# A change to a kernel

A Trainium2 kernel in raw Bass. Each change is traced through the code before it is run; then its result is given, and at the end why.

## The inputs

The reference program's inputs, by name, type and shape:

~~~text
L0_attn_X: float32 [2, 2048, 512]
L0_attn_ln_g: float32 [512]
L0_attn_ln_b: float32 [512]
L0_attn_Wq: float32 [512, 512]
L0_attn_bq: float32 [512]
L0_attn_Wk: float32 [512, 512]
L0_attn_bk: float32 [512]
L0_attn_Wv: float32 [512, 512]
L0_attn_bv: float32 [512]
L0_attn_Wo: float32 [512, 512]
L0_attn_bo: float32 [512]
L0_ffn_gate_up_packed: int32 [2816, 64]
L0_ffn_gate_up_scales: float16 [4, 2816]
L0_ffn_down_packed: int32 [512, 176]
L0_ffn_down_scales: float16 [11, 512]
~~~

## The kernel

This version passes the check below. Parts that the changes do not touch are left out, as marked.

~~~python
import concourse.bass as bass
import concourse.mybir as mybir
F32 = mybir.dt.float32
F16 = mybir.dt.float16
BF16 = mybir.dt.bfloat16
I32 = mybir.dt.int32
U16 = mybir.dt.uint16
ALU = mybir.AluOpType
ACT = mybir.ActivationFunctionType
AX = mybir.AxisListType
B, S, D, H, DH = 2, 2048, 512, 16, 32
T = B * S
I = 1408
IC = I // 128
KC = D // 128
# ... lines 16 to 29 left out
XR0 = XB0 + 8192
# ... lines 31 to 34 left out
class Signal:
    def __init__(self, nc, name, step=1):
        self.sem, self.step, self.n, self.turn = nc.alloc_semaphore(name), step, 0, {}
    def up(self, key=None):
        self.n += self.step
        if key is not None:
            self.turn[key] = self.n
        return self.sem, self.step
    def at(self, key):
        return self.sem, self.turn.get(key, 0)
    def now(self):
        return self.sem, self.n
    def mark(self, key):
        self.turn[key] = self.n
# ... lines 49 to 52 left out
        if key not in self.place:
# ... lines 54 to 62 left out
    def wait_ge(self, sem, value):
        if self.e is not None:
            assert value > 0, sem.name
            if self.seen.get(sem.name, 0) < value:
                self.seen[sem.name] = value
                self.e.wait_ge(sem, value)
    def then_inc(self, sem, value):
        return self
    def matmul(self, *a, **k):
        return self.e.matmul(*a, **k) if self.e else self
    def transpose(self, *a, **k):
        return self.e.transpose(*a, **k) if self.e else self
    def activation(self, *a, **k):
        return self.e.activation(*a, **k) if self.e else self
    def tensor_tensor(self, *a, **k):
        return self.e.tensor_tensor(*a, **k) if self.e else self
    def tensor_scalar(self, *a, **k):
        return self.e.tensor_scalar(*a, **k) if self.e else self
# ... lines 81 to 98 left out
    def dma_start(self, *a, **k):
        return self.e.dma_start(*a, **k) if self.e else self
class Prog:
    def __init__(self, nc, a):
# ... lines 103 to 105 left out
        self.dg = nc.dram_tensor("dg", [IC, 128, 1024], F16).ap()
        self.dd = nc.dram_tensor("dd", [IC, 128, 2 * D], F16).ap()
        self.dk = nc.dram_tensor("dk", [32, 4 * S], F16).ap()
        bank = [nc.alloc_psum_tensor(f"ps{i}", [128, 512], F32) for i in range(2)]
        pair = [nc.alloc_psum_tensor(f"pp{i}", [128, 2, 512], F32) for i in range(3)]
        self.b = [bank[0][:, :], bank[1][:, :]] + [pair[i][:, n, :] for i in range(3) for n in range(2)]
# ... lines 112 to 115 left out
        self.set_signals = self.sign("const_set")
        self.V = self.sign("dve_step")
# ... lines 118 to 121 left out
    def at(self, shape, dt, off):
        self.nuid += 1
        return self.nc.alloc_sbuf_tensor_at(f"sb{self.nuid}", list(shape), dt, offset=BASE + off)
    def sign(self, name, step=1):
        s = Signal(self.nc, name, step)
        self.signals.append(s)
        return s
    def constants(self):
# ... lines 130 to 135 left out
        self.idf = take([128, 128], F32, 512)
        self.idh = take([128, 128], F16, 256)
        self.idb = take([128, 128], BF16, 256)
# ... lines 139 to 142 left out
        self.mv = take([128, 4, 2], F32, 32)
        self.rr = take([128, 8], F32, 32)
        self.rs, self.r4 = self.rr[:, 0:4], self.rr[:, 4:8]
# ... lines 146 to 156 left out
    def ffn_memory(self):
        self.wg = self.at([128, IC, KC, 2, 128], F16, WG0)
        self.wd = self.at([128, IC, 2, D], F16, WD0)
        self.x1 = [self.at([128, KC, 512], F16, X0 + 8192 * i) for i in range(2)]
        self.x2 = [self.at([128, KC, 512], F16, X0 + 8192 * i + 4096) for i in range(2)]
# ... lines 162 to 164 left out
        self.h1 = [self.at([128, 512], F16, H0 + 2048 * i) for i in range(3)]
        self.h2 = [self.at([128, 512], F16, H0 + 6144 + 2048 * i) for i in range(3)]
        self.sil = [self.at([128, 512], F32, H0 + 12288 + 2048 * i) for i in range(2)]
        self.h = [self.at([128, 512], F32, H0 + 16384 + 2048 * i) for i in range(2)]
        self.xb = [self.at([128, 512], F32, XB0 + 2048 * i) for i in range(4)]
        self.xr = [self.at([128, 512], F32, XR0 + 2048 * i) for i in range(4)]
        self.marks = self.at([32, 4, 512], F16, H0)
        self.rows = self.at([16, 128], F32, XR0 + 7168)
        o = X0 + 16384
# ... lines 174 to 179 stand in the diff
        self.qs = self.at([128, 4, 2, S], F16, QS0)
        self.ks = self.at([128, 4, 2, S], F16, C0)
        self.v = self.at([128, 16, D], F32, C0 + 32768)
        o = QS0 + 32768
        self.kp = [self.at([128, 4, S], F16, KP0), self.at([128, 4, S], F16, o)]
        self.qp = [self.at([128, 4, S], F16, o + 65536 - 49152 * i) for i in range(2)]
        self.avn = self.qs[:, :, :, :].rearrange("p g a s -> p g (a s)").bitcast(F32)
def rsqrt_dve(e, p, out, x, scale, eps, mult, w, done=None, key=None):
# ... lines 188 to 190 left out
    e.tensor_scalar(v, x, scale / mult ** 2, eps / mult ** 2, ALU.mult, ALU.add).then_inc(*V.up())
# ... lines 192 to 196 left out
    e.tensor_scalar(g.bitcast(I32), t.bitcast(I32), -1.0, float(0x5F3759DF), ALU.mult, ALU.add).then_inc(*V.up())
    yield
    for n in range(3):
        e.wait_ge(*V.now())
        e.tensor_tensor(t, g, g, ALU.mult).then_inc(*V.up())
        yield
        e.wait_ge(*V.now())
        e.scalar_tensor_tensor(t, t, -0.5, v, ALU.mult, ALU.mult).then_inc(*V.up())
        yield
        e.wait_ge(*V.now())
        e.scalar_tensor_tensor(out if n == 2 else g, t, 1.5, g, ALU.add, ALU.mult).then_inc(
            *(done.up(key) if done and n == 2 else V.up()))
        yield
def norm_dve(e, p, ready, done, key, scale=1.0, eps=1e-5):
    V = p.V
    st, mv, rs, w = p.st, p.mv, p.rs, p.w4
    for tb in range(4):
        e.wait_ge(*ready)
        e.bn_stats(st[:, tb, :], p.xb[tb][:, :]).then_inc(*V.up())
        yield
        e.wait_ge(*V.now())
        e.bn_aggr(mv[:, tb, :], st[:, tb, :]).then_inc(*V.up())
        yield
    yield from rsqrt_dve(e, p, rs[:, :], mv[:, :, 1], scale, eps, 1.0, w)
    e.wait_ge(*V.now())
    for tb in range(4):
        x = p.xb[tb][:, :]
        e.tensor_scalar(x, x, mv[:, tb, 0:1], rs[:, tb:tb + 1], ALU.subtract, ALU.mult).then_inc(*done.up((*key, tb)))
        yield
class Ffn:
    def __init__(self, p, ph):
        self.p, self.ph, self.deq = p, ph, ph == 0
# ... lines 229 to 233 left out
        n = f"f{ph}_"
        self.x_in, self.res_in, self.stored = (p.sign(n + x, 16) for x in ("x_in", "res_in", "stored"))
        self.normed, self.turned = p.sign(n + "normed"), p.sign(n + "turned")
        self.x1_made, self.x2_made = p.sign(n + "x1_made"), p.sign(n + "x2_made")
        self.gu_done, self.ev_act, self.ev_dve = (p.sign(n + x) for x in ("gu_done", "ev_act", "ev_dve"))
        self.added, self.silu_done, self.h_made = (p.sign(n + x) for x in ("added", "silu_done", "h_made"))
        self.h1_made, self.h2_made, self.down_done = (p.sign(n + x) for x in ("h1_made", "h2_made", "down_done"))
        self.y_copied, self.squared, self.x_out = (p.sign(n + x) for x in ("y_copied", "squared", "x_out"))
        self.rms_root, self.isd_root = p.sign(n + "rms_root"), p.sign(n + "isd_root")
        self.rooted = p.sign(n + "rooted")
        self.isd_made, self.rms_made, self.y_scaled = (p.sign(n + x) for x in ("isd_made", "rms_made", "y_scaled"))
        self.last_h, self.last_h2 = p.sign(n + "last_h"), p.sign(n + "last_h2")
        self.final_out = p.sign(n + "final_out")
        self.ring, self.Y = Ring(p.b[0:4]), p.b[4:8]
        if self.deq:
            self.pk_in, self.sc_in, self.vec_in, self.mk_out, self.w_out = (
                p.sign(n + x, 16) for x in ("pk_in", "sc_in", "vec_in", "mk_out", "w_out"))
            self.sc_wide, self.sc_turned, self.sc_kept = (p.sign(n + x) for x in ("sc_wide", "sc_turned", "sc_kept"))
            self.widened = p.sign(n + "widened")
            self.decoded, self.scaled, self.w_turned, self.w_kept, self.wl_kept = (
                p.sign(n + x) for x in ("decoded", "scaled", "w_turned", "w_kept", "wl_kept"))
            self.vec_turned, self.vec_kept = p.sign(n + "vec_turned"), p.sign(n + "vec_kept")
        else:
            self.w_in = [p.sign(f"{n}w_in{i}", 16) for i in range(IC)]
        self.plan = list(self.order())
    def order(self):
        deq, ph = self.deq, self.ph
        if deq:
# ... lines 262 to 278 stand in the diff
            for i in range(IC):
                n = tt * IC + i
                for c in range(KC):
                    for u in (1, 0):
# ... lines 283 to 288 stand in the diff
                        yield "h2", n - 1
                    d = 4 * n + c - LAG
                    if d >= 0:
                        yield "down", d // 4, d % 4
                    yield from slots.get((i, c), ())
                    if first and i + 1 < IC and c < 3:
                        yield "weight", 3 * (i + 1) + c
                    if first and c == 0 and i == 0:
                        yield "decode", 2, 99
                    if first and c >= 2 and i + 3 < IC:
                        yield "decode", i + 3, 4 if c < 3 else 99
                    if tt + 1 < NT:
                        if c == 1 and i >= IC - 4 and not first:
                            yield "turn", tt + 1, i - IC + 4
                        if i == IC - 1 and first:
                            yield "turn", tt + 1, c
# ... lines 305 to 313 left out
                if deq and tt in (2, 3) and i >= 3 and i - 3 + 8 * (tt - 2) < IC:
# ... lines 315 to 324 left out
    def norm_a(self, tt):
        return [("apply", tt, tb) for tb in range(4)]
# ... lines 327 to 340 left out
    def slots(self, tt):
# ... lines 342 to 352 left out
        def every(*chunks):
            return [(i, c) for i in chunks for c in range(KC)]
        if tt + 1 < NT:
            first = self.deq and tt == 0
            steps = self.norm_v(tt + 1)
            place(steps[:4], v(6, 7) if first else v(1, 2), (1, 1, 1, 1))
            if tt:
                place([("roots", tt)] * 18, every(4, 5), (3, 3, 3, 3, 3, 3, 0, 0))
            else:
                place(steps[4:], v(8, 9) if first else v(3, 4), (4, 2, 4, 3))
            place(self.norm_a(tt + 1), a(9, 9) if first else ((5, 3), (6, 1), (6, 2), (6, 3)), (2, 2) if first else (1, 1, 1, 1))
# ... lines 364 to 372 left out
        by = self.ev_act if c == 0 or (c == 1 and u == 1) else self.ev_dve
        return by.at((tt, i, c, u))
    def bank_free(self, key):
# ... lines 376 to 378 left out
        if what == "turn":
            return self.x2_made.at(tuple(at))
        i, part = divmod(at[0], 3)
        return self.w_kept.at(at[0]) if part < 2 else self.wl_kept.at(i)
    def acc_ready(self, n, c, u):
        tt, i = divmod(n, IC)
# ... lines 385 to 387 left out
def ffn_pe(e, p, f):
    ring = f.ring
    for what, *at in f.plan:
        if what == "scales":
            e.wait_ge(*p.set_signals.at("identity"))
            e.wait_ge(*f.sc_wide.at(1))
            for t in range(22):
                k = e.transpose(p.b[4][:, 4 * t:4 * t + 4], p.sc32[0:4, 128 * t:128 * t + 128], p.idf[0:4, 0:4])
            k.then_inc(*f.sc_turned.up(0))
            for t in range(4):
                k = e.transpose(p.b[5][:, 11 * t:11 * t + 11], p.sc32[0:11, 2816 + 128 * t:2944 + 128 * t],
                                p.idf[0:11, 0:11])
            k.then_inc(*f.sc_turned.up(1))
        elif what == "turn":
            tt, c = at
            bank, before = ring.take(("turn", tt, c))
            if before:
                e.wait_ge(*f.bank_free(before))
            elif f.ph == 1:
                e.wait_ge(*p.out.y_made.at((1, 8 + c)))
            for tb in range(4):
                e.wait_ge(*f.normed.at((tt, tb)))
                k = e.transpose(bank[:, 128 * tb:128 * tb + 128], p.xb[tb][:, 128 * c:128 * c + 128], p.idf[:, :])
            k.then_inc(*f.turned.up((tt, c)))
        elif what == "weight":
            i, part = divmod(at[0], 3)
            r = at[0] % 2
            bank, before = ring.take(("weight", at[0]))
# ... lines 416 to 423 stand in the diff
            e.wait_ge(*p.set_signals.at("identity"))
            e.transpose(p.b[7][:, 0:16], p.rows[:, :], p.idf[0:16, 0:16]).then_inc(*f.vec_turned.up(0))
        elif what == "group":
            tt, i, c, u = at
            bank, before = ring.take(("group", tt, i, c, u))
            if before:
                e.wait_ge(*f.bank_free(before))
            e.wait_ge(*f.x2_made.at((tt, c)))
            if f.deq:
# ... lines 433 to 435 left out
            w = p.wg[:, IC - 1 - i, c, u, :]
            e.matmul(bank, w, p.x1[tt % 2][:, c, :], start=True, stop=False)
            e.matmul(bank, w, p.x2[tt % 2][:, c, :], start=False, stop=True).then_inc(*f.gu_done.up((tt, i, c, u)))
        elif what == "down":
# ... lines 440 to 442 left out
            c = slice(128 * tb, 128 * tb + 128)
# ... lines 444 to 446 left out
            if i == 0 and tt == 0:
                e.wait_ge(*(f.vec_kept.at(0) if f.deq else p.out.y_made.at((1, 15))))
            if f.deq:
# ... lines 450 to 454 left out
            e.matmul(y, h2[:, c], p.wd[:, i, 0, :], start=False, stop=i == IC - 1).then_inc(*f.down_done.up((n, tb)))
def widen_act(e, p, f, m):
    i, part = divmod(m, 3)
    if part == 2:
        return
    o = 384 * (i % 2) + 128 * part
# ... lines 461 to 467 stand in the diff
    for what, *at in plan:
        if what == "scales":
            e.wait_ge(*f.sc_in.at("all"))
# ... lines 471 to 476 stand in the diff
            e.activation(p.sg[:, IC:2 * IC, :].rearrange("p a b -> p (a b)"), p.b[4][:, 44:88], ACT.Copy,
                         scale=1.0 / (XS * HS)).then_inc(*f.sc_kept.up(0))
            e.wait_ge(*f.sc_turned.at(1))
            e.activation(p.sd[:, :, :].rearrange("p a b -> p (a b)"), p.b[5][:, 0:44], ACT.Copy).then_inc(
                *f.sc_kept.up(1))
        elif what == "turn":
            tt, c = at
            e.wait_ge(*f.turned.at((tt, c)))
            if tt >= 2 and c == 0:
                e.wait_ge(*f.gu_done.at((tt - 2, IC - 1, KC - 1, 1)))
            e.activation(p.x1[tt % 2][:, c, :], f.ring.of(("turn", tt, c)), ACT.Copy, scale=XS).then_inc(
                *f.x1_made.up((tt, c)))
        elif what == "scaled":
            widen_act(e, p, f, at[0])
        elif what == "weight":
            i, part = divmod(at[0], 3)
# ... lines 493 to 499 stand in the diff
            if at[0] + 2 < 3 * IC:
                widen_act(e, p, f, at[0] + 2)
        elif what == "vectors":
            e.wait_ge(*f.mk_out.at("all"))
        elif what == "evac":
            tt, i, c, u = at
# ... lines 506 to 510 left out
            if f.deq:
                e.wait_ge(*f.sc_kept.at(0))
            if c == 0:
# ... lines 514 to 517 left out
                e.activation(p.acc[u][n % 3][:, :], f.ring.of(("group", *at)), ACT.Copy, scale=s).then_inc(
                    *f.ev_act.up((tt, i, c, u)))
            else:
                if n >= 2:
                    e.wait_ge(*f.added.at(n - 2))
                e.activation(p.tmp[n % 2][:, :], f.ring.of(("group", *at)), ACT.Copy, scale=s).then_inc(
# ... lines 524 to 535 left out
        elif what == "h1":
# ... lines 537 to 540 left out
            e.activation(p.h1[n % 3][:, :], p.h[n % 2][:, :], ACT.Copy).then_inc(*f.h1_made.up(n))
        elif what == "down":
            n, tb = at
            tt, i = divmod(n, IC)
            if i == IC - 1:
                e.wait_ge(*f.down_done.at((n, tb)))
                if f.final(tt):
                    e.wait_ge(*f.squared.now())
                    e.activation(p.junk[:, :], f.Y[tb], ACT.Square, accum_out=p.ss[:, tb:tb + 1]).then_inc(
                        *f.squared.up((tt, tb)))
                    continue
# ... lines 552 to 558 stand in the diff
            e.activation(x, x, ACT.Identity, scale=p.rs[:, tb:tb + 1], bias=p.w4[:, 0, tb:tb + 1]).then_inc(
                *f.normed.up((tt, tb)))
        elif what == "last" and at[0] < NT - 1:
            tt, tb = at
            y = p.ysb[tb][:, :]
            e.wait_ge(*(f.rms_root if tt < NT - 1 else f.rms_made).at(tt))
            e.activation(y, y, ACT.Copy, scale=p.r4[:, tb:tb + 1]).then_inc(*f.y_scaled.up((tt, tb)))
        elif what == "square" and not f.final(at[0]):
            tt, tb = at
            e.wait_ge(*f.y_copied.at((tt, tb)))
            if f.squared.n:
                e.wait_ge(*f.squared.now())
            e.activation(p.junk[:, :], p.ysb[tb][:, :], ACT.Square, accum_out=p.ss[:, tb:tb + 1]).then_inc(
                *f.squared.up((tt, tb)))
# ... lines 573 to 579 stand in the diff
    for m in range(4):
        sh = 9 - 4 * m
        e.tensor_scalar(p.vv[:, m, half], u, abs(sh), 0x1E00,
                        ALU.logical_shift_left if sh >= 0 else ALU.logical_shift_right,
                        ALU.bitwise_and).then_inc(*p.V.up(("bits", i, m)))
        yield
    v = p.vv[:, :, half]
    e.wait_ge(*p.V.at(("bits", i, 3)))
    e.tensor_scalar(v, v, 0x7000, None, ALU.add).then_inc(*p.V.up(("sign", i)))
    yield
    e.wait_ge(*p.V.at(("sign", i)))
    e.tensor_scalar(v, v, 0x8E00, None, ALU.bitwise_and).then_inc(*p.V.up())
    f.decoded.turn[i] = p.V.n
    yield
def ffn_dve(e, p, f, plan, gens):
    V = p.V
    for what, *at in plan:
        if what == "stat":
            tt, tb = at
            e.wait_ge(*f.x_in.at(tt))
            e.bn_stats(p.st[:, tb, :], p.xb[tb][:, :]).then_inc(*V.up())
            e.wait_ge(*V.now())
            e.bn_aggr(p.mv[:, tb, :], p.st[:, tb, :]).then_inc(*V.up(("mv", f.ph, tt)))
        elif what == "isd":
            tt = at[0]
# ... lines 605 to 610 stand in the diff
                gens["d", i] = decode_dve(e, p, f, i)
            for _ in range(k):
                next(gens["d", i], 0)
        elif what == "turn":
            tt, c = at
            e.wait_ge(*f.x1_made.at((tt, c)))
            if tt >= 2 and c == 0:
                e.wait_ge(*f.gu_done.at((tt - 2, IC - 1, KC - 1, 1)))
            e.scalar_tensor_tensor(p.x2[tt % 2][:, c, :], f.ring.of(("turn", tt, c)), XS, p.x1[tt % 2][:, c, :],
                                   ALU.mult, ALU.subtract).then_inc(*f.x2_made.up((tt, c)))
        elif what == "weight":
            i, part = divmod(at[0], 3)
            if part == 2:
                e.wait_ge(*f.w_kept.at(at[0]))
                e.tensor_tensor(p.wd[:, i, 1, :], f.ring.of(("weight", at[0])), p.wd[:, i, 0, :],
                                ALU.subtract).then_inc(*f.wl_kept.up(i))
        elif what == "vectors":
# ... lines 628 to 630 left out
            e.tensor_scalar(p.bias[:, 2, :], p.bias[:, 2, :], SC, None, ALU.mult).then_inc(*f.vec_kept.up(1))
            e.tensor_scalar(p.bias[:, 0:2, :], p.bias[:, 0:2, :], PS, None, ALU.mult).then_inc(*f.vec_kept.up(2))
        elif what == "evac":
# ... lines 634 to 639 left out
            if f.deq:
                e.wait_ge(*f.sc_kept.at(0))
            e.wait_ge(*f.acc_ready(n, c, u))
            e.scalar_tensor_tensor(a, f.ring.of(("group", *at)), p.sg[:, IC * u + i, c:c + 1], a, ALU.mult,
# ... lines 644 to 648 left out
        elif what == "silu":
            n = at[0]
            if f.deq and n < IC:
                gate_dve(e, p, f, n)
            elif n == NT * IC - 1:
# ... lines 654 to 656 left out
                e.tensor_tensor(p.h[n % 2][:, :], p.sil[n % 2][:, :], p.acc[1][n % 3][:, :], ALU.mult).then_inc(
                    *f.last_h.up(n))
        elif what == "h2" and at[0] == NT * IC - 1:
# ... lines 660 to 662 left out
            e.tensor_tensor(p.h2[n % 3][:, :], p.h[n % 2][:, :], p.h1[n % 3][:, :], ALU.subtract).then_inc(
                *f.last_h2.up(n))
        elif what == "last" and at[0] == NT - 1:
# ... lines 666 to 670 left out
            e.scalar_tensor_tensor(x, f.Y[tb] if f.ph else p.ysb[tb][:, :], p.r4[:, tb:tb + 1], x, ALU.mult, ALU.add).then_inc(
# ... lines 672 to 682 left out
def isd_dve(e, p, f, tt):
    yield from rsqrt_dve(e, p, p.rs[:, :], p.mv[:, :, 1], 1.0, 1e-5, 1.0, p.w4)
    e.wait_ge(*p.V.now())
    e.scalar_tensor_tensor(p.w4[:, 0, :], p.mv[:, :, 0], -1.0, p.rs[:, :], ALU.mult, ALU.mult).then_inc(*f.isd_made.up(tt))
    yield
def roots_pool(e, p, f, tt):
    R, ahead = f.rooted, tt + 1 == NT
    c = slice(4, 8) if ahead and f.ph else slice(0, 8)
    v, g, t = p.w8[:, 0, c], p.w8[:, 1, c], p.w8[:, 2, c]
    e.wait_ge(*f.squared.at((tt - 1, 3)))
    if f.rooted.n:
        e.wait_ge(*f.rooted.now())
    e.tensor_scalar(p.w8[:, 0, 4:8], p.ss[:, :], 4.0 / D, 4e-6, ALU.mult, ALU.add).then_inc(*R.up())
    if not (ahead and f.ph):
        scale, eps = (1.0 + 1e-5, 1e-10) if ahead else (1.0, 1e-5)
        e.wait_ge(*p.V.at(("mv", f.ph, tt + 1)))
        e.tensor_scalar(p.w8[:, 0, 0:4], p.mv[:, :, 1], scale, eps, ALU.mult, ALU.add).then_inc(*R.up())
    yield
    e.wait_ge(*R.now())
    e.tensor_scalar(g.bitcast(I32), v.bitcast(I32), -0.5, float(0x5F3759DF), ALU.mult, ALU.add).then_inc(*R.up())
    yield
    e.wait_ge(*R.now())
    e.tensor_scalar(v, v, -0.5, None, ALU.mult).then_inc(*R.up())
    e.tensor_tensor(t, g, g, ALU.mult).then_inc(*R.up())
    yield
    for n in range(3):
        e.wait_ge(*R.now())
        e.tensor_tensor(t, t, v, ALU.mult).then_inc(*R.up())
# ... lines 711 to 715 left out
        e.tensor_tensor(p.rr[:, c] if n == 2 else g, t, g, ALU.mult).then_inc(
            *(f.rms_root.up(tt - 1) if n == 2 else R.up()))
        yield
        if n < 2:
            e.wait_ge(*R.now())
            e.tensor_tensor(t, g, g, ALU.mult).then_inc(*R.up())
            yield
    if not ahead:
        e.wait_ge(*f.rms_root.at(tt - 1))
        e.tensor_scalar(t[:, 0:4], p.mv[:, :, 0], -1.0, None, ALU.mult).then_inc(*R.up())
        yield
        e.wait_ge(*R.now())
        e.tensor_tensor(p.w4[:, 0, :], t[:, 0:4], p.rs[:, :], ALU.mult).then_inc(*f.isd_root.up(tt + 1))
        yield
def ahead_dve(e, p, f):
    q = p.qkv
    for tb in range(4):
        e.wait_ge(*q.x_in.at((0, 0)))
        e.bn_stats(p.st[:, tb, :], p.xb[tb][:, :]).then_inc(*p.V.up())
        yield
        e.wait_ge(*p.V.now())
        e.bn_aggr(p.mv[:, tb, :], p.st[:, tb, :]).then_inc(*p.V.up(("mv", 0, NT)))
        yield
    e.wait_ge(*f.rms_root.at(NT - 2))
    for tb in range(4):
        x = p.xb[tb][:, :]
        e.tensor_scalar(x, x, p.mv[:, tb, 0:1], p.rs[:, tb:tb + 1], ALU.subtract, ALU.mult).then_inc(
            *q.normed.up((0, 0, tb)))
        yield
def gate_dve(e, p, f, n):
# ... lines 746 to 749 left out
    e.tensor_tensor(p.h[n % 2][:, :], p.sil[n % 2][:, :], p.acc[1][n % 3][:, :], ALU.mult).then_inc(*f.h_made.up(n))
def constants_pool(e, p):
    c = p.set_signals
    e.memset(p.idf[:, :], 0.0).then_inc(*c.up("i0"))
# ... lines 754 to 757 left out
    e.affine_select(out=p.idf[:, :], in_=p.idf[:, :], compare_op=ALU.not_equal, fill=1.0, base=0,
# ... lines 759 to 766 left out
    e.tensor_copy(p.idh[:, :], p.idf[:, :]).then_inc(*c.up())
    e.tensor_copy(p.idb[:, :], p.idf[:, :]).then_inc(*c.up("idb"))
# ... lines 769 to 773 left out
def halves(f, n):
    if f.deq and n < IC:
        return (slice(0, 256), (n, "half")), (slice(256, 512), n)
    return (slice(0, 512), n),
def ffn_pool(e, p, f, plan):
    roots = {}
    for what, *at in plan:
        if what in ("scaled", "weight"):
            todo = [at[0]] if what == "scaled" else [at[0] + 2] if at[0] + 2 < 3 * IC else []
            for m in todo:
                i, part = divmod(m, 3)
                if part < 2:
                    continue
                o = 384 * (i % 2) + 128 * part
                v = p.vv[:, :, o:o + 128].bitcast(F16).rearrange("p b (g q) -> p g q b", g=4)
                s = p.sd[:, :, i].unsqueeze(2).unsqueeze(3).broadcast_to([128, 4, 32, 4])
                e.wait_ge(p.V.sem, f.decoded.turn.get(i, 0))
# ... lines 791 to 793 left out
                w = p.w32[m % 2][:, :, :].rearrange("p g (q b) -> p g q b", b=4)
                for g, key in ((0, (m, "half")), (2, m)):
                    g = slice(g, g + 2)
                    e.tensor_tensor(w[:, g], v[:, g], s[:, g], ALU.mult).then_inc(*f.scaled.up(key))
# ... lines 798 to 809 left out
        elif what == "silu":
            n = at[0]
            if not (f.deq and n < IC) and n < NT * IC - 1:
# ... lines 813 to 818 left out
                e.tensor_tensor(p.h[n % 2][:, :], p.sil[n % 2][:, :], p.acc[1][n % 3][:, :], ALU.mult).then_inc(
# ... lines 820 to 831 left out
        elif what == "h2" and at[0] < NT * IC - 1:
# ... lines 833 to 836 left out
            for x, key in halves(f, n):
                e.tensor_tensor(p.h2[n % 3][:, x], p.h[n % 2][:, x], p.h1[n % 3][:, x], ALU.subtract).then_inc(
                    *f.h2_made.up(key))
def weight_pieces(p, i):
    return ((p.wg[:, IC - 1 - i, :, :, :].rearrange("p a b c -> p (a b c)"), p.dg[i]),
            (p.wd[:, i, :, :].rearrange("p a b -> p (a b)"), p.dd[i]))
def ffn_load_sp(e, p, f, tt):
    if tt >= 1:
        e.wait_ge(*f.turned.at((tt - 1, KC - 1)))
    if f.ph == 1:
        e.wait_ge(*p.out.stored[tt % 4].at((tt // 4, 3)))
    for tb in range(4):
        e.dma_start(p.xb[tb][:, :], f.src[tt, tb]).then_inc(*f.x_in.up(tt))
# ... lines 850 to 863 stand in the diff
    e.dma_start(p.bvb[:, :], a["L0_attn_bv"].partition_broadcast(128)).then_inc(*f.vec_in.up())
    e.dma_start(p.bob[:, :], a["L0_attn_bo"].partition_broadcast(128)).then_inc(*f.vec_in.up("all"))
    e.wait_ge(*p.set_signals.at("marks"))
    for r in range(4):
        e.dma_start(p.dk.rearrange("p (j r s) -> p j r s", j=4, r=4)[:, :, r, :], p.marks[:, :, :]).then_inc(
            *f.mk_out.up("all"))
def ffn_sp(e, p, f, plan):
    for what, *at in plan:
# ... lines 872 to 877 left out
        elif what == "residual":
# ... lines 879 to 881 left out
            elif f.deq:
# ... lines 883 to 890 left out
        elif what == "keep":
            i = at[0]
            e.wait_ge(*f.wl_kept.at(IC - 1))
            for s, d in weight_pieces(p, i):
                e.dma_start(d, s).then_inc(*f.w_out.up("all"))
        elif what == "ahead":
            q = p.qkv
            e.wait_ge(*f.turned.at((NT - 1, KC - 1)))
            q.load_sp(e, 0, 0)
            e.wait_ge(*f.gu_done.at((0, IC - 1, KC - 1, 1)))
            for n in (1, 0, 2):
                q.weight_sp(e, 0, n)
class Qkv:
    def __init__(self, p):
        self.p = p
        self.raw = [[p.at([128, KC, D], F32, o) for o in raw]
                    for raw in ((A0 + 24576, A0 + 32768, A0 + 65536), (C0 + 24576, C0, XR0))]
        o = QS0 + 32768
        self.wh = [p.at([128, KC, D], F16, o + 8192 + 8192 * i) for i in range(3)]
        self.wl = [p.at([128, KC, D], F16, o + 12288 + 8192 * i) for i in range(3)]
# ... lines 911 to 913 left out
        self.xh = [p.at([128, KC, 512], F16, xo[i]) for i in range(2)]
        self.xl = [p.at([128, KC, 512], F16, xo[i] + 8192) for i in range(2)]
        self.x_in = p.sign("q_x_in", 16)
        self.w_in = [p.sign(f"q_w_in{n}", 16) for n in range(3)]
        names = ("normed", "turned", "xnt_made", "xh_made", "xl_made", "wh_made", "wl_made", "proj_done", "q_wide",
                 "q_hi", "q_lo", "v_made")
        (self.normed, self.turned, self.xnt_made, self.xh_made, self.xl_made, self.wh_made, self.wl_made,
         self.proj_done, self.q_wide, self.q_hi, self.q_lo, self.v_made) = (p.sign("q_" + x) for x in names)
        self.src = p.xa.rearrange("(b n t p) d -> b n t p d", b=B, t=4, p=128)
        self.ring = [Ring(p.b[2:8]) for _ in range(B)]
    def load_sp(self, e, b, tt):
# ... lines 925 to 928 left out
        for tb in range(4):
            e.dma_start(p.xb[tb][:, :], self.src[b, tt, tb]).then_inc(*self.x_in.up((b, tt)))
# ... lines 931 to 933 left out
    def norm(self, e, b, tt):
        yield from norm_dve(e, self.p, self.x_in.at((b, tt)), self.normed, (b, tt), 1.0 + 1e-5, 1e-10)
    def order(self, b):
        f = self.p.f[0]
        tail = (f.finish_a(NT - 1), f.finish_v(NT - 1), f.finish_y(NT - 1)) if b == 0 else ([], [], [])
        yield "turn", 0, 0
        yield "turn", 0, 1
        yield "split", 1, 0
        yield "turn", 0, 2
        yield "turn", 0, 3
# ... lines 944 to 951 left out
        if b == 0:
            yield from (("split", 2, c) for c in range(KC))
# ... lines 954 to 959 left out
        for tt in range(4):
# ... lines 961 to 972 left out
            if tt < 3:
                for tb in range(4):
                    yield "values", tt, tb
                    yield "turn", tt + 1, tb
# ... lines 977 to 983 left out
def qkv_project(e, p, b, tt, key, lh, ll, rh, rl):
    q = p.qkv
    bank, before = q.ring[b].take(key)
    if before:
        e.wait_ge(*q.bank_free(b, before))
    for c in range(KC):
        e.wait_ge(*q.xl_made.at((b, tt, c)))
        e.matmul(bank, lh(c), rh(c), start=c == 0, stop=False)
        e.matmul(bank, lh(c), rl(c), start=False, stop=False)
        k = e.matmul(bank, ll(c), rh(c), start=False, stop=c == KC - 1)
        if c < KC - 1:
# ... lines 995 to 997 left out
def values_pe(e, p, b, tt, tb):
    q, i, c0 = p.qkv, tt % 2, slice(128 * tb, 128 * tb + 128)
# ... lines 1000 to 1002 left out
def features_pe(e, p, b, tt, f, n):
    q, i, fs = p.qkv, tt % 2, slice(128 * f, 128 * f + 128)
# ... lines 1005 to 1007 left out
def qkv_pe(e, p, b):
    q = p.qkv
    for what, *at in q.order(b):
        if what == "turn":
# ... lines 1012 to 1015 left out
            elif b == 0:
                e.wait_ge(*p.f[0].ev_dve.at((NT - 1, IC - 1, KC - 1, 1)))
            else:
                e.wait_ge(*p.out.y_made.at((0, 15)))
            for tb in range(4):
                e.wait_ge(*q.normed.at((b, tt, tb)))
# ... lines 1022 to 1035 left out
def qkv_act(e, p, b):
    q = p.qkv
    for what, *at in q.order(b):
        if what == "turn":
# ... lines 1040 to 1044 left out
            elif b == 0:
                e.wait_ge(*p.f[0].w_out.at("all"))
            e.activation(q.xnt[c % 2][:, :], p.b[c % 2], ACT.Identity, scale=p.bias[:, 0, c:c + 1],
                         bias=p.bias[:, 1, c:c + 1]).then_inc(*q.xnt_made.up((b, tt, c)))
        elif what == "split":
# ... lines 1050 to 1055 left out
            e.activation(q.wh[n][:, :, x], q.raw[b][n][:, :, x], ACT.Copy, scale=PS).then_inc(*q.wh_made.up((b, n, f)))
# ... lines 1057 to 1069 left out
def qkv_dve(e, p, b):
    q = p.qkv
    gens = {}
    for what, *at in q.order(b):
        if what == "turn":
# ... lines 1075 to 1082 left out
            elif c == 0 and tt == 0 and b == 0:
                e.wait_ge(*p.f[0].w_out.at("all"))
            e.tensor_copy(q.xh[i][:, c, :], q.xnt[c % 2][:, :]).then_inc(*q.xh_made.up((b, tt, c)))
            e.wait_ge(*q.xh_made.now())
            e.tensor_tensor(q.xl[i][:, c, :], q.xnt[c % 2][:, :], q.xh[i][:, c, :], ALU.subtract).then_inc(
                *q.xl_made.up((b, tt, c)))
        elif what == "split":
# ... lines 1090 to 1092 left out
            e.scalar_tensor_tensor(q.wl[n][:, :, x], q.raw[b][n][:, :, x], PS, q.wh[n][:, :, x], ALU.mult,
                                   ALU.subtract).then_inc(*q.wl_made.up((b, n, f)))
# ... lines 1095 to 1126 left out
def features_pool(e, p, b, tt, f, n):
# ... lines 1128 to 1131 left out
    e.tensor_tensor(dst[:, f, 1, ts], q.q32[s][:, :], dst[:, f, 0, ts], ALU.subtract).then_inc(
# ... lines 1133 to 1142 left out
class Att:
# ... lines 1144 to 1173 left out
    def stack_sp(self, e, b, hg, x=slice(0, S), key="all"):
# ... lines 1175 to 1191 left out
        if hg < 2 and key == "all":
            e.wait_ge(*p.f[0].mk_out.at("all"))
# ... lines 1194 to 1208 left out
    def order(self, b):
        steps, banks = self.steps, self.banks[b]
        N, out, parts = len(steps), [], []
        units, turn = list(self.max_units()), 0
# ... lines 1213 to 1233 left out
        for tb in range(4):
# ... lines 1235 to 1257 left out
        while line:
# ... lines 1259 to 1265 left out
            first = 4 * n + j < 4 * m + 8
# ... lines 1267 to 1403 left out
        self.where, self.before, self.last = {}, {}, {}
# ... lines 1405 to 1407 left out
def att_bank_wait(e, p, b, key):
    t, before = p.att, p.att.banks[b].before[key]
    bank = t.banks[b].where[key]
    if before is None:
        if bank < 2:
            e.wait_ge(*p.qkv.xnt_made.at((b, 3, 2 + bank)))
# ... lines 1414 to 1423 left out
def att_pe(e, p, b):
# ... lines 1425 to 1427 left out
    for what, *at in t.plan[b]:
# ... lines 1429 to 1438 left out
        elif what == "max":
# ... lines 1440 to 1443 left out
            bank = att_bank_wait(e, p, b, ("max", *at))
# ... lines 1445 to 1452 left out
        elif what == "rows":
            hg, qt = at
            g = (4 * hg + qt) % 2
            bank = att_bank_wait(e, p, b, ("rows", *at))
# ... lines 1457 to 1461 left out
        elif what == "score":
# ... lines 1463 to 1466 left out
            bank = att_bank_wait(e, p, b, ("score", n, j))
# ... lines 1468 to 1503 left out
def att_act(e, p, b):
# ... lines 1505 to 1508 left out
    for i in range(2):
        e.activation(t.mc[i][:, :, :], p.mS[:, :].rearrange("p (a b) -> p a b", a=4), ACT.Copy, scale=0.0).then_inc(
            *t.cleared.up((b, i)))
    for what, *at in t.plan[b]:
# ... lines 1513 to 1516 left out
        elif what == "rows":
# ... lines 1518 to 1523 left out
            e.activation(p.qp[hg % 2][96:128, 0, 512 * qt:512 * qt + 512], p.b[t.banks[b].where["rows", hg, qt]][96:128, :],
                         ACT.Copy).then_inc(*t.row_kept.up((b, hg, qt)))
# ... lines 1526 to 1546 left out
        elif what == "weigh":
            n = at[0]
            hg, qt, kt = t.steps[n]
            if kt == 4 * qt + 3:
# ... lines 1551 to 1553 left out
                e.activation(p.avn[:, hg, 512 * qt:512 * qt + 512], p.b[6], ACT.Copy).then_inc(
# ... lines 1555 to 1593 left out
def invert_dve(e, p, b, hg, qt, c):
# ... lines 1595 to 1602 left out
    else:
        e.wait_ge(*V.at("inv"))
        if 4 * hg + qt:
            e.wait_ge(*t.normed.at((b, *divmod(4 * hg + qt - 1, 4))))
# ... lines 1607 to 1617 left out
def att_pool(e, p, b):
    t = p.att
    for what, *at in t.plan[b]:
# ... lines 1621 to 1628 left out
        elif what == "level":
# ... lines 1630 to 1633 left out
            e.tensor_tensor(x, x, t.rec[:, :], ALU.mult).then_inc(*t.normed.up((b, hg, qt)))
# ... lines 1635 to 1678 left out
def out_wo_act(e, p, b, c):
    o = p.out
    e.wait_ge(*o.w_in.at(b))
    e.activation(o.wraw[:, c, :], o.wraw[:, c, :], ACT.Copy, scale=PS).then_inc(*o.wh_made.up())
    e.wait_ge(*o.wh_made.now())
    e.activation(o.wh[:, c, :], o.wraw[:, c, :], ACT.Copy).then_inc(*o.wh_made.up((b, c)))
def out_wo_pool(e, p, b, c):
    o = p.out
    e.wait_ge(*o.wh_made.at((b, c)))
    e.tensor_tensor(o.wl[:, c, :], o.wraw[:, c, :], o.wh[:, c, :], ALU.subtract).then_inc(*o.low_made.up((b, "w", c)))
def out_split_act(e, p, b, q, c):
    o = p.out
    e.wait_ge(*p.att.normed.at((b, c, q)))
# ... lines 1692 to 1697 left out
    e.activation(o.ah[q % 2][:, c, :], p.avn[:, c, 512 * q:512 * q + 512], ACT.Copy).then_inc(*o.ah_made.up((b, q, c)))
def out_split_low(e, p, b, q, c, made):
    o = p.out
    e.wait_ge(*o.ah_made.at((b, q, c)))
    e.tensor_tensor(o.al[q % 2][:, c, :], p.avn[:, c, 512 * q:512 * q + 512], o.ah[q % 2][:, c, :],
                    ALU.subtract).then_inc(*made.up((b, q, c)))
# ... lines 1704 to 1706 left out
        q, tb = divmod(n, 4)
# ... lines 1708 to 1730 left out
def out_dve(e, p, b):
    o = p.out
    beside = p.qkv.norm(e, 1, 0) if b == 0 else norm_dve(e, p, p.f[1].x_in.at(0), p.f[1].normed, (0,))
    for n in range(16):
        q, tb = divmod(n, 4)
# ... lines 1736 to 1741 left out
        e.scalar_tensor_tensor(x, p.b[n % 8], 1.0 / PS ** 2, x, ALU.mult, ALU.add).then_inc(*o.y_made.up((b, n)))
# ... lines 1743 to 1750 left out
def out_sp(e, p, b):
# ... lines 1752 to 1757 left out
    else:
        e.wait_ge(*o.stored[0].at((0, 3)))
        for tb in range(4):
            e.dma_start(p.xb[tb][:, :], f.src[0, tb]).then_inc(*f.x_in.up(0))
# ... lines 1762 to 1768 left out
    else:
        e.wait_ge(*p.f[0].w_out.at("all"))
# ... lines 1771 to 1857 left out
~~~

## The check

Each version is built for the chip and then run in the instruction-level simulator with its race detector on. The run must end, and the outputs must be finite and agree with the reference within bounds. A version can fail by a data race, a semaphore race, a deadlock, NaN or inf, wrong values, a read of memory that it has not written, or a refusal by the build. The simulator fills memory that was never written with NaN and refuses most reads of bytes that still belong to an earlier tile.

## Change 1, to the kernel above

~~~diff
--- before.py
+++ after.py
@@ -174,6 +174,7 @@
         self.pk = self.at([128, IC, 192], I32, o)
         self.vv = self.at([128, 4, 768], U16, o + 8448)
         self.w32 = [self.at([128, 4, 128], F32, XR0 + 2048 * i) for i in range(2)]
+        self.w16 = [self.at([128, 4, 128], F16, XR0 + 2048 * i) for i in range(2)]
         self.sc16 = self.at([11, 2816 + 512], F16, A0 + 24576 + 13312)
         self.sc32 = self.at([11, 2816 + 512], F32, A0 + 24576)
     def attention_memory(self):
@@ -262,17 +263,21 @@
             yield "scales",
             yield from self.norm_v(0)
             yield from self.norm_a(0)
+            yield "scales_kept",
             yield "decode", 0, 99
+            yield "turn", 0, 0
             yield "scaled", 0
             yield "scaled", 1
             yield "decode", 1, 99
-        for c in range(KC):
-            yield "turn", 0, c
+            yield "turn", 0, 1
+            yield "weight", 0
+            yield "weight", 1
+            yield "turn", 0, 2
+            yield "turn", 0, 3
+        else:
+            for c in range(KC):
+                yield "turn", 0, c
         yield "load", 1
-        if deq:
-            for m in range(3):
-                yield "weight", m
-            yield "vectors",
         for tt in range(NT):
             first = deq and tt == 0
             slots = self.slots(tt)
@@ -283,6 +288,9 @@
                         yield "group", tt, i, c, u
                     for u in (1, 0) if c == 0 else (0, 1):
                         yield "evac", tt, i, c, u
+                    if first and n == 0 and c == 0:
+                        yield "weight", 2
+                        yield "vectors",
                     if c == 1 and n:
                         yield "h1", n - 1
                     if c == 1 and n:
@@ -416,8 +424,13 @@
             if before:
                 e.wait_ge(*f.bank_free(before))
             e.wait_ge(*f.wide(at[0]))
+            if at[0] == 0:
+                e.wait_ge(*p.set_signals.at("idb"))
             for g in range(4):
-                k = e.transpose(bank[:, 128 * g:128 * g + 128], p.w32[r][:, g, :], p.idf[:, :])
+                if part < 2:
+                    k = e.transpose(bank.bitcast(F16)[:, 128 * g:128 * g + 128], p.w16[r][:, g, :], p.idh[:, :])
+                else:
+                    k = e.transpose(bank[:, 128 * g:128 * g + 128], p.w32[r][:, g, :], p.idf[:, :])
             k.then_inc(*f.w_turned.up(at[0]))
         elif what == "vectors":
             e.wait_ge(*f.vec_in.at("all"))
@@ -461,7 +474,7 @@
     e.wait_ge(p.V.sem, f.decoded.turn.get(i, 0))
     if m >= 2:
         e.wait_ge(*f.w_turned.at(m - 2))
-    e.activation(p.w32[m % 2][:, :, :].rearrange("p g (q b) -> p g q b", b=4),
+    e.activation(p.w16[m % 2][:, :, :].rearrange("p g (q b) -> p g q b", b=4),
                  p.vv[:, :, o:o + 128].bitcast(F16).rearrange("p b (g q) -> p g q b", g=4), ACT.Copy,
                  scale=16384.0).then_inc(*f.widened.up(m))
 def ffn_act(e, p, f, plan):
@@ -471,6 +484,7 @@
             e.activation(p.sc32[0:4, 0:2816], p.sc16[0:4, 0:2816], ACT.Copy).then_inc(*f.sc_wide.up(0))
             e.activation(p.sc32[0:11, 2816:3328], p.sc16[0:11, 2816:3328], ACT.Copy, scale=16384.0 * HS).then_inc(
                 *f.sc_wide.up(1))
+        elif what == "scales_kept":
             e.wait_ge(*f.sc_turned.at(0))
             e.activation(p.sg[:, 0:IC, :].rearrange("p a b -> p (a b)"), p.b[4][:, 0:44], ACT.Copy,
                          scale=1.0 / XS).then_inc(*f.sc_kept.up("gate"))
@@ -493,7 +507,8 @@
             bank = f.ring.of(("weight", at[0]))
             e.wait_ge(*f.w_turned.at(at[0]))
             if part < 2:
-                e.activation(p.wg[:, IC - 1 - i, :, part, :], bank.rearrange("p (g o) -> p g o", g=4), ACT.Copy).then_inc(
+                e.activation(p.wg[:, IC - 1 - i, :, part, :],
+                             bank.bitcast(F16)[:, 0:512].rearrange("p (g o) -> p g o", g=4), ACT.Copy).then_inc(
                     *f.w_kept.up(at[0]))
             else:
                 e.activation(p.wd[:, i, 0, :], bank, ACT.Copy).then_inc(*f.w_kept.up(at[0]))
@@ -552,7 +567,7 @@
                 if tt:
                     e.wait_ge(*f.x_out.at((tt - 1, tb)))
                 e.activation(p.ysb[tb][:, :], f.Y[tb], ACT.Copy).then_inc(*f.y_copied.up((tt, tb)))
-        elif what == "apply":
+        elif what == "apply" and (at[0] or at[1] < 2):
             tt, tb = at
             x = p.xb[tb][:, :]
             e.wait_ge(*(f.isd_root if tt > 1 else f.isd_made).at(tt))
@@ -573,7 +588,7 @@
 def decode_dve(e, p, f, i):
     half = slice(384 * (i % 2), 384 * (i % 2) + 384)
     u = p.pk[:, :, :].rearrange("p a b -> p (a b)").bitcast(U16)[:, 384 * i:384 * i + 384]
-    e.wait_ge(*f.pk_in.at("all"))
+    e.wait_ge(*f.pk_in.at("first" if i < 2 else "all"))
     if i >= 2:
         e.wait_ge(*f.wide(3 * (i - 2) + 1))
         e.wait_ge(*f.wide(3 * (i - 2) + 2))
@@ -605,6 +620,11 @@
             if ("n", tt) not in gens:
                 gens["n", tt] = isd_dve(e, p, f, tt)
             next(gens["n", tt])
+        elif what == "apply" and at[0] == 0 and at[1] >= 2:
+            x, tb = p.xb[at[1]][:, :], at[1]
+            e.wait_ge(*f.isd_made.at(0))
+            e.tensor_scalar(x, x, p.mv[:, tb, 0:1], p.rs[:, tb:tb + 1], ALU.subtract, ALU.mult).then_inc(
+                *f.normed.up((0, tb)))
         elif what == "decode":
             i, k = at
             if ("d", i) not in gens:
@@ -850,14 +870,16 @@
 def first_sp(e, p, f):
     a = p.a
     ffn_load_sp(e, p, f, 0)
-    e.dma_start(p.sc16[0:4, 0:2816], a["L0_ffn_gate_up_scales"]).then_inc(*f.sc_in.up())
-    e.dma_start(p.sc16[0:11, 2816:3328], a["L0_ffn_down_scales"]).then_inc(*f.sc_in.up("all"))
     gu = a["L0_ffn_gate_up_packed"].rearrange("(u i p) w -> u p i w", u=2, p=128)
-    for u in range(2):
-        e.dma_start(p.pk[:, :, 64 * u:64 * u + 64], gu[u]).then_inc(*f.pk_in.up())
     dn = a["L0_ffn_down_packed"].rearrange("(h p) (i w) -> h p i w", p=128, w=16)
-    for h in range(4):
-        e.dma_start(p.pk[:, :, 128 + 16 * h:144 + 16 * h], dn[h]).then_inc(*f.pk_in.up("all"))
+    for part, key in ((slice(0, 2), "first"), (slice(2, IC), "all")):
+        for u in range(2):
+            e.dma_start(p.pk[:, part, 64 * u:64 * u + 64], gu[u][:, part]).then_inc(*f.pk_in.up())
+        for h in range(4):
+            e.dma_start(p.pk[:, part, 128 + 16 * h:144 + 16 * h], dn[h][:, part]).then_inc(*f.pk_in.up(key))
+        if key == "first":
+            e.dma_start(p.sc16[0:4, 0:2816], a["L0_ffn_gate_up_scales"]).then_inc(*f.sc_in.up())
+            e.dma_start(p.sc16[0:11, 2816:3328], a["L0_ffn_down_scales"]).then_inc(*f.sc_in.up("all"))
     for n, name in enumerate(("ln_g", "ln_b", "bq", "bk")):
         e.dma_start(p.rows[4 * n:4 * n + 4, :], a[f"L0_attn_{name}"].rearrange("(c p) -> c p", p=128)).then_inc(
             *f.vec_in.up())
~~~

### Trace

1. Diff, in order.
 - Allocation: `w16` is two F16 [128,4,128] tiles (1024 bytes per partition) at `XR0 + 2048 * i`, on the first half of each `w32`.
 - `order()`: adds `scales_kept`, interleaves turns with weights 0 and 1, and moves weight 2 and `vectors` behind the first evac.
 - PE weight: parts 0 and 1 become F16 transposes with `idh`, behind a wait on `idb`.
 - `widen_act`: writes `w16`.
 - `ffn_act`: the scale copies move under `scales_kept`, and parts 0 and 1 are read from PSUM as F16.
 - ACT `apply`: skips (0,2) and (0,3).
 - `decode_dve`: waits on `pk_in` key "first" for i < 2.
 - DVE: gains `apply` for tb 2 and 3, incrementing `f.normed`.
 - `first_sp`: splits the `pk` loads at i = 2 and reorders the scales.

2. `w16` space. It reuses addresses inside `w32`, so nothing grows. Could part 2 of chunk 0 (m = 2, `w32[0]`) overwrite `w16[0]` before PE has read it? The Pool waits for that write are among lines left out (791-793). On the ACT side `widen_act` waits `w_turned.at(m - 2)`; m = 3 waits for m = 1, and m = 4 waits for part 2's transpose. That half closes; the Pool half is not visible.

3. PE weight operands. `bank.bitcast(F16)` turns [128,512] F32 into [128,1024] F16. For g = 0..3 the outputs are columns 0-127, 128-255, 256-383 and 384-511, so 1024 bytes of one 2 KiB bank. A transpose writes the input dtype, and each run is even in length and starts on a 4-byte boundary, so the Trainium skill's PSUM page puts each element at its own address. ACT reads `[:, 0:512]` as F16, and a read of PSUM may have any dtype. `idh` is written by Pool before `idb`, and the `idb` wait covers it. The scaled 4-bit values multiplied by 16384 were already converted to F16 for `wg`, so widening to F16 first loses nothing visible. This closes.

4. Ring order. With `Ring(p.b[0:4])`, the takes are turn 0, turn 1, weight 0, weight 1 on banks 0 to 3, then turn 2 and turn 3 on banks 0 and 1. Does turn 2 wait for turn 0's readers? `bank_free(("turn",0,0))` gives `x2_made`, made by DVE after `x1_made`, so both readers are done. The engines share `f.plan`, so `ring.of` agrees. The first group takes bank 2 behind weight 0's `w_kept`. No cycle appears in this part: turn 0 on ACT follows `scales_kept`, whose inputs come from PE's earlier `scales` step.

5. Weight 2 after evac (0,0,0,*). It is needed first by `down` on chunk 0, which comes LAG steps later. LAG is among the lines left out, and so are most of the PE `down` waits. No finding here.

6. `scales_kept`. `sg` and `sd` are now written after the applies. Evac waits `sc_kept.at(0)`; Pool's scaled waits are left out. The ACT increments keep their order "gate", 0, 1. Banks 4 and 5 are not in the ring. This closes on the printed lines.

7. `pk_in` counts. The step is 16. The first pass issues two `gu` DMAs (16, 32) and four `dn` DMAs (48, 64, 80, 96), so "first" is 96. The second pass raises the same semaphore to 112, 128, ..., 192, and "all" is 192. `decode_dve` for i = 0 therefore waits `pk_in >= 96`.

8. Is anything placed between the two batches? `first_sp` issues the two scale DMAs there and has no `wait_ge`. All twelve `pk` DMAs can be in flight together. The Trainium skill's DMA page says that completion is not FIFO per issuing engine, and that two DMAs in flight on one semaphore let a later one's engine increments fill an earlier one's count. For example, five first-batch DMAs plus the seventh DMA give 5*16 + 16 = 96 with one `dn` piece of chunks 0 and 1 missing. The wait at 96 can be met by different increments. Decode of chunk 0 reads `u = ...[:, 384 * i:384 * i + 384]`, which spans both `gu` and all `dn` pieces. The old code waited only for the full total, 192, which no other increments can supply. The printed code elsewhere gives overlapping streams separate semaphores (`w_in` per chunk, `stored[tt % 4]`). This fault is open.

9. `f.normed`. ACT still makes (0,0) and (0,1); DVE now makes (0,2) and (0,3) on the same Signal. Both wait `isd_made.at(0)` and neither waits for the other. `up` numbers keys in emission order. If DVE is emitted first, (0,2)=1, (0,3)=2, (0,0)=3, (0,1)=4; PE waits >= 3 for tb 0, which one DVE and two ACT increments, or two and one, can meet. If ACT is emitted first, (0,0)=1, and DVE's increment for tb 2 can meet that wait while ACT is still writing `xb[0]`.

10. The second order goes further. ACT would also number its later tiles, `NT` = 8 taken as T/512, giving 2 + 28 = 30, so (0,2)=31 and (0,3)=32. PE's first turn would wait for 31 before tiles that depend on that turn, which is a deadlock. The emission order is in lines left out, so this stays possible. The semaphore ambiguity exists in either order.

11. DVE `apply` itself. It reads `mv` and `rs`, computed earlier on DVE and covered by the `isd_made` wait, whose producer follows `rs`. `tensor_scalar` with [128,1] scalars is the form in `norm_dve`. This closes.

12. Ranking. The `pk_in` wait at 96 is ambiguous on every schedule and is reached at the first decode, and `normed` has a second ambiguity of the same kind. A deadlock depends on unseen emission order, and stale `pk` data depends on timing. The forecast is a semaphore race, most firmly on `pk_in`, with the hang from step 10 as the alternative.

Verdict before the run: it fails with a semaphore race (chance of passing: 4 in 100).

### Result

The version failed with a semaphore race.

~~~text
SemaphoreRace: DVE (I-18332) waits for semaphore $130 f0_pk_in >= 96, which can be met by SP (I-202) (incremented it to 16), SP (I-203) (incremented it to 32), SP (I-204) (incremented it to 48), SP (I-205) (incremented it to 64), SP (I-206) (incremented it to 80), SP (I-207) (incremented it to 96) and also by SP (I-210) (incremented it to 112), SP (I-211) (incremented it to 128), SP (I-212) (incremented it to 144), SP (I-213) (incremented it to 160), SP (I-214) (incremented it to 176), SP (I-215) (incremented it to 192): on hardware the wait may pass after either.
~~~

## Why change 1 failed

Another version passed the same check. Against the failing version (the hunks that bear on the fault; one other is left out):

~~~diff
--- before.py
+++ after.py
@@ -241,7 +241,7 @@
         self.h1_made, self.h2_made, self.down_done = (p.sign(n + x) for x in ("h1_made", "h2_made", "down_done"))
         self.y_copied, self.squared, self.x_out = (p.sign(n + x) for x in ("y_copied", "squared", "x_out"))
         self.rms_root, self.isd_root = p.sign(n + "rms_root"), p.sign(n + "isd_root")
-        self.rooted = p.sign(n + "rooted")
+        self.rooted, self.normed_dve = p.sign(n + "rooted"), p.sign(n + "normed_dve")
         self.isd_made, self.rms_made, self.y_scaled = (p.sign(n + x) for x in ("isd_made", "rms_made", "y_scaled"))
         self.last_h, self.last_h2 = p.sign(n + "last_h"), p.sign(n + "last_h2")
         self.final_out = p.sign(n + "final_out")
@@ -251,6 +251,7 @@
                 p.sign(n + x, 16) for x in ("pk_in", "sc_in", "vec_in", "mk_out", "w_out"))
             self.sc_wide, self.sc_turned, self.sc_kept = (p.sign(n + x) for x in ("sc_wide", "sc_turned", "sc_kept"))
             self.widened = p.sign(n + "widened")
+            self.pk_first = p.sign(n + "pk_first", 16)
             self.decoded, self.scaled, self.w_turned, self.w_kept, self.wl_kept = (
                 p.sign(n + x) for x in ("decoded", "scaled", "w_turned", "w_kept", "wl_kept"))
             self.vec_turned, self.vec_kept = p.sign(n + "vec_turned"), p.sign(n + "vec_kept")
@@ -414,7 +415,7 @@
             elif f.ph == 1:
                 e.wait_ge(*p.out.y_made.at((1, 8 + c)))
             for tb in range(4):
-                e.wait_ge(*f.normed.at((tt, tb)))
+                e.wait_ge(*(f.normed_dve if f.deq and tt == 0 and tb >= 2 else f.normed).at((tt, tb)))
                 k = e.transpose(bank[:, 128 * tb:128 * tb + 128], p.xb[tb][:, 128 * c:128 * c + 128], p.idf[:, :])
             k.then_inc(*f.turned.up((tt, c)))
         elif what == "weight":
@@ -588,7 +589,7 @@
 def decode_dve(e, p, f, i):
     half = slice(384 * (i % 2), 384 * (i % 2) + 384)
     u = p.pk[:, :, :].rearrange("p a b -> p (a b)").bitcast(U16)[:, 384 * i:384 * i + 384]
-    e.wait_ge(*f.pk_in.at("first" if i < 2 else "all"))
+    e.wait_ge(*(f.pk_first if i < 2 else f.pk_in).at("all"))
     if i >= 2:
         e.wait_ge(*f.wide(3 * (i - 2) + 1))
         e.wait_ge(*f.wide(3 * (i - 2) + 2))
@@ -620,11 +621,11 @@
             if ("n", tt) not in gens:
                 gens["n", tt] = isd_dve(e, p, f, tt)
             next(gens["n", tt])
-        elif what == "apply" and at[0] == 0 and at[1] >= 2:
+        elif what == "apply" and at[0] == 0 and at[1] >= 2 and f.deq:
             x, tb = p.xb[at[1]][:, :], at[1]
             e.wait_ge(*f.isd_made.at(0))
             e.tensor_scalar(x, x, p.mv[:, tb, 0:1], p.rs[:, tb:tb + 1], ALU.subtract, ALU.mult).then_inc(
-                *f.normed.up((0, tb)))
+                *f.normed_dve.up((0, tb)))
         elif what == "decode":
             i, k = at
             if ("d", i) not in gens:
@@ -874,9 +875,11 @@
     dn = a["L0_ffn_down_packed"].rearrange("(h p) (i w) -> h p i w", p=128, w=16)
     for part, key in ((slice(0, 2), "first"), (slice(2, IC), "all")):
         for u in range(2):
-            e.dma_start(p.pk[:, part, 64 * u:64 * u + 64], gu[u][:, part]).then_inc(*f.pk_in.up())
+            e.dma_start(p.pk[:, part, 64 * u:64 * u + 64], gu[u][:, part]).then_inc(
+                *(f.pk_first if key == "first" else f.pk_in).up())
         for h in range(4):
-            e.dma_start(p.pk[:, part, 128 + 16 * h:144 + 16 * h], dn[h][:, part]).then_inc(*f.pk_in.up(key))
+            e.dma_start(p.pk[:, part, 128 + 16 * h:144 + 16 * h], dn[h][:, part]).then_inc(
+                *(f.pk_first if key == "first" else f.pk_in).up("all"))
         if key == "first":
             e.dma_start(p.sc16[0:4, 0:2816], a["L0_ffn_gate_up_scales"]).then_inc(*f.sc_in.up())
             e.dma_start(p.sc16[0:11, 2816:3328], a["L0_ffn_down_scales"]).then_inc(*f.sc_in.up("all"))
~~~

The deciding rule comes from the Trainium skill's DMA page, and the message applies it: a shared count does not say which in-flight DMA has landed.

The loop over `(slice(0, 2), "first"), (slice(2, IC), "all")` issues six DMAs per part, all on `f.pk_in` with step 16. The first part brings it to 6 × 16 = 96, and the second runs from 112 to 192. No wait stands between the parts. `decode_dve` for `i < 2` waits at "first", 96. Increments of a second-part DMA can fill the place of a first-part DMA that has not landed. The message gives this as I-202 to I-207 against I-210 to I-215.

The repair declares `self.pk_first` and sends the first part's six DMAs to it. `decode_dve` waits on `(f.pk_first if i < 2 else f.pk_in).at("all")`. Each semaphore now ends at 96, its full total, so no outside increment can meet either wait. This is a cure and does not merely silence the check.

A chip would be exposed too. The same page reports stale partitions on trn2 when two DMAs in flight share a semaphore. Here the first decodes could read words of `pk` that have not arrived. That outcome was not run.

The trace in hindsight. The forecast was right. Steps 7 and 8 decided it: 96 for "first", 192 for "all", and no wait between the parts.

Step 8 has one false statement, "The old code waited only for the full total, 192". The old loops issued 2 + 4 = 6 DMAs, so that total was 96. The old wait was safe because nothing raised `pk_in` past 96.

Steps 9 and 10 named a second fault, two engines incrementing `f.normed`. The message does not report it. The passing version does not have it: DVE increments `normed_dve`, and PE waits on that for `tb >= 2` where `f.deq` and `tt == 0`. The hang in step 10 rested on unseen emission order and remains not run.

Steps 2, 5 and 6 left parts to omitted lines. The pass supports those doubts being closed in the simulator.

To carry over. When a load is split so that a consumer can start after its first part, check whether DMAs of the later part raise the same semaphore with no wait between them. If they do, the count for the first part does not prove that it landed.
